# A change to a kernel

A Trainium2 kernel in raw Bass. Each change is traced through the code before it is run; then its result is given, and at the end why.

## The inputs

From the reference program:

~~~python
kernel_name = 'mk_flamingo_gated_d2_seqx_r4_cd7c8f'
~~~

The reference program's inputs, by name, type and shape:

~~~text
x: float32 [2, 1024, 256]
ctx_1024: float32 [2, 154, 256]
mask_BxS2_bk0: bool [2, 154]
g_xattn: float32 [2]
g_ffn: float32 [2]
L0_xattn_W: float32 [256, 256]
L0_xattn_b: float32 [256]
L0_ffn_Wg: float32 [8, 256, 1024]
L0_ffn_Wu: float32 [8, 256, 1024]
L0_ffn_Wd: float32 [8, 1024, 256]
L1_xattn_ln_gamma: float32 [256]
L1_xattn_ln_beta: float32 [256]
L1_xattn_Wq: float32 [256, 512]
L1_xattn_Wkv: float32 [256, 1024]
L1_xattn_Wout: float32 [512, 256]
L1_ffn_wg: float32 [256, 8]
L1_ffn_W: float32 [8, 256, 256]
L1_ffn_b: float32 [8, 256]
~~~

## The kernel

This version passes the check below. Parts that the changes do not touch are left out, as marked.

~~~python
import numpy as np
import concourse.bass as bass
from concourse import mybir
from contextlib import ExitStack
F32 = mybir.dt.float32
F32R = mybir.dt.float32r
BF16 = mybir.dt.bfloat16
U32 = mybir.dt.uint32
U8 = mybir.dt.uint8
ALU = mybir.AluOpType
ACT = mybir.ActivationFunctionType
AX = mybir.AxisListType
P = 128
EPS = 1e-5
MASKED = -2.0 ** 100
class Arena:
    def __init__(self, nc, start, end):
        self.nc, self.at, self.end = nc, start, end
    def take(self, name, shape, dt, size=4):
        n = size
        for d in shape[1:]:
            n *= d
        t = self.nc.alloc_sbuf_tensor_at(name, shape, dt, offset=self.at)
        self.at += -(-n // 32) * 32
        assert self.at <= self.end, (name, self.at, self.end)
        return t
class Steps:
    def __init__(self, sem):
        self.sem, self.base, self.n = sem, 0, 0
    def did(self, ins):
        ins.then_inc(self.sem, 1)
        self.n += 1
    def value(self):
        return self.base + self.n
    def round(self, trip, per_trip):
        self.base, self.n, self.per_trip = trip * per_trip, 0, per_trip
    def round_over(self):
        assert self.n == self.per_trip, (self.n, self.per_trip)
    def enter(self, trip, per_trip):
        self.start = self.base + self.n
        self.per_trip = per_trip
        self.base, self.n = trip * per_trip + self.start, 0
    def leave(self, trips):
        assert self.n == self.per_trip, (self.n, self.per_trip)
        self.base, self.n = self.start + trips * self.per_trip, 0
# ... lines 46 to 48 left out
def flamingo_kernel(nc, x, ctx, mask, g_xattn, g_ffn, W0, b0, Wg, Wu, Wd, gamma, beta, Wq, Wkv, Wout, wgate, We, be, out):
    B, S, D = x.shape
# ... lines 51 to 56 left out
    E = wgate.shape[1]
    T = B * S
    NT = T // P
    CT = 4
    CH = CT * P
    NC = NT // CT
# ... lines 63 to 65 left out
    FP = 2 * P
    NQ = NE0 * (F // FP)
    PAIRS = NC // 2
    GROUPS = PAIRS * NQ
# ... lines 70 to 77 left out
    SUM_BANK = {"g": 0, "u": 3}
    FORK_BANK = {"g": 1, "u": 4}
    TAIL_BANK = {"g": 2, "u": 5}
    DOWN_BANK = (6, 7)
    W_11, W_12, W_22, W_S1, W_S2, W_S3, W_S4 = range(7)
# ... lines 83 to 85 left out
    EARLY, LATE = range(CT - 2), range(CT - 2, CT)
    EARLY_T, LATE_T, LAST_LOGITS, LAST_LOC = 2, 1, (3, 1), 3
    WE_PS = (2, 0)
    DENSE_PS = (4, 6, 5, 7)
# ... lines 90 to 118 left out
    We_v = We.rearrange("e (k p) h -> e p k h", p=P)
    ROW = D + 4
    R_X, R_RSTD, R_SHIFT, R_GATE, R_TOKEN = slice(0, D), *(slice(D + i, D + i + 1) for i in range(4))
# ... lines 122 to 127 stand in the diff
        base = -(-nc.sbuf_base // 32) * 32
        end = nc.sbuf_usable_end // 32 * 32
        keep = Arena(nc, base, end)
        x_res = keep.take("x_res", [P, NT, D], F32)
        ident = keep.take("ident", [P, P], F32)
# ... lines 133 to 141 stand in the diff
        mhalf = keep.take("mhalf", [P, 8], F32)
        gammac = keep.take("gammac", [P, KB], F32)
        betac = keep.take("betac", [P, KB], F32)
        LANES = NC + 3
        LN_FRONT, LN_FRONT2, LN_ROUTE = range(NC, LANES)
        stats = [keep.take(f"stats{i}", [P, CT, 6], F32) for i in range(LANES)]
        mv = [keep.take(f"mv{i}", [P, CT, 2], F32) for i in range(LANES)]
# ... lines 149 to 175 left out
        BLOCKS = ("11", "12", "21", "22")
        st = Arena(nc, keep.at, sa.at)
        s11, s21 = st.take("s11", [P, CH], F32), st.take("s21", [P, CH], F32)
        half12 = {X: st.take(f"half12_{X}", [P, CH], F32) for X in "gu"}
        half22 = {X: st.take(f"half22_{X}", [P, CH], F32) for X in "gu"}
        hid = {h: st.take(f"hid{h}", [P, CH], F32) for h in BLOCKS[:2]}
# ... lines 182 to 188 stand in the diff
        xop_hi, xop_lo, xop_raw = [], [], []
        for p in range(PAIRS):
            xop_hi.append(sb.take(f"xop_hi{p}", [P, 7, CH], F32R))
            xop_raw.append(Arena(nc, sb.at, end).take(f"xop_raw{p}", [P, 7, CH], F32))
            xop_lo.append(sb.take(f"xop_lo{p}", [P, 7, CH], F32R))
        xop_end = sb.at
        w_at, w_hi, w_lo, w_raw, wd_hi, wd_lo = [], [], [], [], [], []
        for i in range(2):
            w_at.append(sb.at)
            w_hi.append(sb.take(f"w_hi{i}", [P, 2, 7, P], F32R))
            w_raw.append(Arena(nc, sb.at, end).take(f"w_raw{i}", [P, 2, 7, P], F32))
            w_lo.append(sb.take(f"w_lo{i}", [P, 2, 7, P], F32R))
            wd_hi.append(sb.take(f"wd_hi{i}", [P, 2, D], F32R))
            wd_lo.append(sb.take(f"wd_lo{i}", [P, 2, D], F32R))
        raw_at = sb.at
        raw_gu = [sb.take(f"raw_gu{i}", [P, 2, KB, FP], F32) for i in range(2)]
# ... lines 205 to 210 stand in the diff
        sw = Arena(nc, w_at[0], w_at[1])
        we_raw = [sw.take(f"we_raw{e}", [P, KB, D], F32) for e in range(E)]
        sk = Arena(nc, w_at[1], raw_at)
        k1T = sk.take("k1T", [P, HB, AK], F32)
        rt = {k: sk.take(f"rt_{k}", [P, CT, E], F32) for k in
              ("d", "e", "p", "top", "score", "one", "before", "m1", "m2")}
# ... lines 217 to 255 left out
        bank = [stack.enter_context(nc.psum_tensor(f"bank{i}", [P, 512], F32)) for i in range(8)]
        x_in = [sem(f"x_in{u}") for u in range(NC)]
        ctx_in, w0_in, small_in, wc_in, wout_in, we_in = (
            sem(n) for n in ("ctx_in", "w0_in", "small_in", "wc_in", "wout_in", "we_in"))
        consts_ready, slots_empty = sem("consts_ready"), sem("slots_empty")
        pool_steps, dve_steps = sem("pool_steps"), sem("dve_steps")
        prep_pe, prep_act, prep_dve = sem("prep_pe"), sem("prep_act"), sem("prep_dve")
        var_ready = [sem(f"var_ready{i}") for i in range(LANES)]
        rstd_ready = [sem(f"rstd_ready{i}") for i in range(LANES)]
        front_steps, ln4_steps, route_steps = sem("front_steps"), sem("ln4_steps"), sem("route_steps")
        a_ln1, a_xnT_ps, a_xnT, a_sc_ps, a_nmax, a_probs, a_pT_ps, a_pT, a_out_ps, a_res, a_ln2, a_x2T_ps = (
            sem(n) for n in ("a_ln1", "a_xnT_ps", "a_xnT", "a_sc_ps", "a_nmax", "a_probs", "a_pT_ps", "a_pT",
                             "a_out_ps", "a_res", "a_ln2", "a_x2T_ps"))
        x_raw_ready = sem("x_raw_ready")
# ... lines 270 to 276 stand in the diff
            {X: sem(f"{n}_{X}") for X in "gu"} for n in ("forked", "p5_kept", "u2_kept", "sum12", "sum22"))
        silu_ready, hid_ready, hi_ready, lo_ready = (
            {h: sem(f"{n}{h}") for h in BLOCKS} for n in ("silu_ready", "hid_ready", "hi_ready", "lo_ready"))
        down_ps, acc_added = sem("down_ps"), sem("acc_added")
        c_v = sem("c_v")
        c_prep_act = sem("c_prep_act")
        c_yT_ps, c_ln, c_xnT_ps, c_xnT, c_xn_lo, c_q_ps, c_q, c_x2 = (
            sem(n) for n in ("c_yT_ps", "c_ln", "c_xnT_ps", "c_xnT", "c_xn_lo", "c_q_ps", "c_q", "c_x2"))
        c_sim_ps, c_nmax, c_probs, c_rden, c_norm, c_pT_ps, c_pT_act, c_pT_dve, c_o_ps, c_o, c_out_ps, c_res = (
            sem(n) for n in ("c_sim_ps", "c_nmax", "c_probs", "c_rden", "c_norm", "c_pT_ps", "c_pT_act", "c_pT_dve",
                             "c_o_ps", "c_o", "c_out_ps", "c_res"))
        r_ln, r_xnT_ps, r_xnT, r_logit_ps, r_shift, r_exp, r_one, r_loc_ps, r_loc_read, r_x, r_slot, scattered = (
            sem(n) for n in ("r_ln", "r_xnT_ps", "r_xnT", "r_logit_ps", "r_shift", "r_exp", "r_one", "r_loc_ps",
                             "r_loc_read", "r_x", "r_slot", "scattered"))
        e_wT_ps, e_wT = sem("e_wT_ps"), sem("e_wT")
        e_x_in = [sem(f"e_x_in{e}") for e in range(E)]
        e_xn, e_xT_ps, e_xT, e_y_ps, e_base, e_y = (sem(n) for n in ("e_xn", "e_xT_ps", "e_xT", "e_y_ps", "e_base", "e_y"))
        late_ps, late_dve = sem("late_ps"), sem("late_dve")
        x_stored, stored = sem("x_stored"), sem("stored")
# ... lines 296 to 298 left out
        def inside(n):
            return 0 <= n < GROUPS
        def quarter(n):
            return n % PAIRS if n < 2 * PAIRS else n // PAIRS
        def pair(n):
            return n // PAIRS if n < 2 * PAIRS else n % PAIRS
        def groups_through(q):
# ... lines 306 to 311 stand in the diff
            alu.tensor_tensor(out=raw[:, to, :], in0=raw[:, a, :], in1=raw[:, b, :],
                              op=ALU.subtract).then_inc(x_sum_ready[p], 1)
        def x_first_sum(alu, eng, p):
# ... lines 315 to 326 left out
        def x_lo_out(alu, eng, p, i):
# ... lines 328 to 330 left out
            alu.tensor_tensor(out=xop_lo[p][:, s, :], in0=xop_raw[p][:, s, :],
                              in1=xop_hi[p][:, s, :].bitcast(F32), op=ALU.subtract).then_inc(x_lo_ready[p], 1)
        @block.sync
        def _(sp):
            for u in range(NC):
                sp.dma_start(x_res[:, u * CT:(u + 1) * CT, :], x_v[:, u * CT:(u + 1) * CT, :]).then_inc(x_in[u], 16)
                if u == 0:
                    sp.wait_ge(w0_in, 32)
            def load_weights(q):
# ... lines 340 to 351 stand in the diff
                                 empty_row[:].unsqueeze(1).to_broadcast([P, NT, ROW])).then_inc(slots_empty, 16)
# ... lines 353 to 362 stand in the diff
                sp.wait_ge(c_res, chunk * CT + n)
                sp.dma_start(out_v[:, ts, :], x_res[:, ts, :]).then_inc(x_stored, 16)
            sp.dma_start(Wouts[:], Wout.rearrange("(k p) n -> p k n", p=P)).then_inc(wout_in, 16)
            sp.dma_start(be_all[:].rearrange("p e d -> p (e d)"),
# ... lines 367 to 369 left out
            sp.wait_ge(scattered, 16 * (NT - len(LATE)))
            for e in range(E):
                sp.dma_start(xr[e][:], slots_v[e]).then_inc(e_x_in[e], 16)
            sp.wait_ge(x_stored, 16 * NC)
            for i in range(len(LATE)):
                t = NT - len(LATE) + i
                sp.wait_ge(c_res, NT + i + 1)
                sp.dma_start(out_v[:, t, :], x_res[:, t, :]).then_inc(x_stored, 16)
            sp.wait_ge(x_stored, 16 * (NC + len(LATE)))
            sp.wait_ge(stored, 16 * UNITS)
        @block.gpsimd
        def _(pool):
            steps = Steps(pool_steps)
            def wait_apart(s, value):
                if isinstance(value, int):
                    pool.wait_ge(s, value)
                else:
                    value = pool.to_reg(value)
                    pool.wait_ge(pool_steps, steps.value())
                    pool.wait_ge(s, value)
# ... lines 390 to 400 left out
            pool.wait_ge(pool_steps, steps.value())
            nc.gpsimd.affine_select(out=ident[:], in_=ident[:], compare_op=ALU.not_equal, fill=1.0, base=0,
                                    pattern=[[-1, P]], channel_multiplier=1)
            nc.gpsimd.affine_select(out=before[:], in_=before[:], compare_op=ALU.is_gt, fill=0.0, base=0,
                                    pattern=[[1, P]], channel_multiplier=-1).then_inc(consts_ready, 1)
            def power(lane, n, count, first=0):
                pool.wait_ge(var_ready[lane], count)
# ... lines 408 to 455 stand in the diff
                pool.wait_ge(consts_ready, 3)
                for n in range(PB):
                    if len(block_heads(n)) == 2:
                        edge = block_heads(n)[1] * KEYS - n * P
                        nc.gpsimd.affine_select(out=vmask[:, n, 0:1], in_=vmask[:, n, 0:1], compare_op=ALU.is_gt, fill=0.0,
                                                base=edge, pattern=[[0, 1]], channel_multiplier=-1)
                        ins = nc.gpsimd.affine_select(out=vmask[:, n, 1:2], in_=vmask[:, n, 1:2], compare_op=ALU.is_gt, fill=1.0,
                                                      base=edge, pattern=[[0, 1]], channel_multiplier=-1)
                ins.then_inc(consts_ready, 1)
            def keep_own_heads(b, groups):
                for g in groups:
                    of = P_BLOCKS[g]
                    pool.wait_ge(c_prep_act, C_VALUES + 3 * b + g + 1)
                    v = V1[:, b, of[0]:of[-1] + 1, :, :].rearrange("p n s d -> p (n s) d")
                    own = vmask[:, of[0]:of[-1] + 1, :].rearrange("p n s -> p (n s)")
                    nc.gpsimd.tensor_tensor(out=v, in0=v, in1=own.unsqueeze(2).to_broadcast([P, 2 * len(of), HD]),
# ... lines 472 to 491 stand in the diff
                    pool.wait_ge(c_rden, 2 * (c * CT + j) + half + 1)
                    nc.gpsimd.tensor_tensor(out=PC[j % 2][:, heads, :], in0=PC[j % 2][:, heads, :],
                                            in1=rdenC[j % 2][:, heads].unsqueeze(2).to_broadcast([P, HH, KEYS]),
                                            op=ALU.mult).then_inc(c_norm, 1)
            def scatter(r, of=range(CT), to=slot_c, src=rows):
# ... lines 497 to 508 left out
            def late_bias_rest():
                pool.wait_ge(consts_ready, 7)
                row = slice(LO, LO + 1)
                nc.gpsimd.tensor_tensor(out=be_hl[row, :], in0=be_all[row, :, :].rearrange("p e d -> p (e d)"),
                                        in1=be_hl[row, :].bitcast(F32), op=ALU.subtract).then_inc(consts_ready, 1)
# ... lines 514 to 538 left out
            def x_low(f):
                for k in range(KB):
                    pool.wait_ge(c_xnT, 2 * (KB * f + k) + 2)
                    nc.gpsimd.tensor_tensor(out=xnT_lo[:, k, :], in0=xnTc[:, k, :], in1=xnT_hi[:, k, :].bitcast(F32),
                                            op=ALU.subtract).then_inc(c_xn_lo, 1)
# ... lines 544 to 551 stand in the diff
            power(LN_FRONT, CT, 1)
            keep_own_heads(0, range(2))
            power(LN_FRONT2, CT, 1)
# ... lines 555 to 575 left out
        def _(act):
            act.dma_start(ctx_s[:], ctx_v).then_inc(ctx_in, 16)
            act.dma_start(W0s[:], W0.rearrange("(k p) e -> p k e", p=P)).then_inc(w0_in, 16)
# ... lines 579 to 604 left out
            def x_raw_out(u):
                p, to = u // 2, ((X_11, X_21), (X_T3, X_22))[u % 2]
# ... lines 607 to 643 left out
            def fork(n, X):
# ... lines 645 to 647 left out
                if n >= 1:
                    act.wait_ge((silu_ready if X == "g" else hid_ready)["21"], n)
                nc.scalar.copy(bank[FORK_BANK[X]][:], bank[SUM_BANK[X]][:]).then_inc(forked[X], 1)
            def keep_p5(n, X):
# ... lines 652 to 654 left out
                if n >= 1:
                    act.wait_ge(hid_ready["22"], n)
                nc.scalar.copy(half22[X][:], bank[TAIL_BANK[X]][:]).then_inc(p5_kept[X], 1)
            def keep_u2(n, X):
# ... lines 659 to 661 left out
                if n >= 1:
                    act.wait_ge(hid_ready["12"], n)
                nc.scalar.copy(half12[X][:], bank[FORK_BANK[X]][:]).then_inc(u2_kept[X], 1)
            def silu_psum(n, h, out, ps, signal):
# ... lines 666 to 668 left out
                if n >= 1:
                    act.wait_ge(hid_ready[h], n)
                nc.scalar.activation(out[:], ps[:], ACT.Silu).then_inc(silu_ready[h], 1)
            def silu_sum(n, h, half, signal):
                if not inside(n):
                    return
# ... lines 675 to 699 stand in the diff
                silu_psum(n, "21", s21, bank[FORK_BANK["g"]], p4_ps)
                if n == 0:
                    x_raw_out(3)
                if n == 1:
                    x_hi_rest(1)
                hi_part(n, "22")
                hi_part(n, "12")
            def xnT_out(f):
                for k in range(KB):
# ... lines 709 to 712 left out
                    nc.scalar.copy(xnT_hi[:, k, :], xnTc[:, k, :]).then_inc(c_xnT, 1)
# ... lines 714 to 842 left out
        def _(pe):
# ... lines 844 to 944 left out
            def three(ps, w, w_low, a, a_low, start=False):
                mm(ps, w, a, start=start, stop=False, skip_group_check=True)
                mm(ps, w, a_low, start=False, stop=False, skip_group_check=True)
                return mm(ps, w_low, a, start=False, stop=True, skip_group_check=True)
# ... lines 949 to 969 left out
            def product5(n, X):
                if not inside(n):
                    return
                if n >= 1:
                    pe.wait_ge(sum12[X], n)
                product(n, X, W_S1, X_T1, TAIL_BANK, True).then_inc(p5_ps[X], 1)
            def product6(n, X):
# ... lines 977 to 980 left out
                product(n, X, W_S2, X_T2, FORK_BANK).then_inc(p6_ps[X], 1)
            def product7(n, X):
# ... lines 983 to 985 left out
                product(n, X, W_S3, X_T3, FORK_BANK).then_inc(p7_ps[X], 1)
            def product3(n, X):
# ... lines 988 to 990 left out
                product(n, X, W_S4, X_22, TAIL_BANK).then_inc(p3_ps[X], 1)
            def product4(n, X):
                if not inside(n):
                    return
                pe.wait_ge(sum22[X], n + 1)
                product(n, X, W_22, X_T4, FORK_BANK).then_inc(p4_ps[X], 1)
            def down(n, part):
# ... lines 998 to 1018 stand in the diff
                        ins = tr(bank[banks[j // 2]][:, j % 2 * D + m * P:j % 2 * D + (m + 1) * P],
                                 sums[:, m, first + j * P:first + (j + 1) * P], ident[:])
                    if j % 2:
                        ins.then_inc(c_yT_ps, 1)
            pe.wait_ge(gu_ready, 1)
# ... lines 1024 to 1061 stand in the diff
                    ins = mm(bank[m][:, 0:AK], Wkvs[:, k, m * P:(m + 1) * P], ctxT[:, k, :], start=k == 0, stop=k == KB - 1)
                ins.then_inc(prep_pe, 1)
            def queries(f):
                pe.wait_ge(consts_ready, 6)
# ... lines 1066 to 1077 left out
            def wait_apart(s, value):
                if not isinstance(value, int):
                    value = pe.to_reg(value)
                pe.wait_ge(consts_ready, 1)
                pe.wait_ge(s, value)
# ... lines 1083 to 1140 left out
            def early_transposes():
                pe.wait_ge(r_ln, NC)
                for k in range(KB):
                    for j in EARLY:
                        at = (k * len(EARLY) + j) * P
                        ins = tr(bank[EARLY_T][:, at:at + P], xn4[:, j, k * P:(k + 1) * P], ident[:])
                    ins.then_inc(r_xnT_ps, 1)
            def late_transposes(i):
                pe.wait_ge(r_ln, NC + i + 1)
                for k in range(KB):
                    at = i * D + k * P
# ... lines 1152 to 1158 left out
            def locations(r, of=range(CT), part=0, ps=7):
                pe.wait_ge(r_one, r + part + 1)
                at, n = D + CT * E, len(of)
# ... lines 1162 to 1165 left out
            def chunk(c, front, route):
# ... lines 1167 to 1214 left out
                    transpose_chunk(xnC2, (0, 1), 0, c_xnT_ps)
                project(c, 3)
                if front:
# ... lines 1218 to 1224 stand in the diff
                    first, heads = n * P % KEYS, block_heads(n)
                    cols = slice(INNER + heads[0] * HD, INNER + (heads[-1] + 1) * HD)
                    for k in range(KB):
# ... lines 1228 to 1259 left out
            def dense(i):
# ... lines 1261 to 1270 left out
                ps, two = bank[DENSE_PS[i % n]][:], slice(2 * g * D, (2 * g + 2) * D)
# ... lines 1272 to 1320 left out
        def _(dve):
            steps = Steps(dve_steps)
            front, ln4, route = Steps(front_steps), Steps(ln4_steps), Steps(route_steps)
            def own(done=steps):
                dve.wait_ge(done.sem, done.value())
            def wait_apart(s, value):
                if isinstance(value, int):
                    dve.wait_ge(s, value)
                else:
                    value = dve.to_reg(value)
# ... lines 1331 to 1451 left out
            def sum_22(n, X):
                if not inside(n):
                    return
                dve.wait_ge(p7_ps[X], n + 1)
                dve.wait_ge(p5_kept[X], n + 1)
                nc.vector.tensor_tensor(out=half22[X][:], in0=bank[FORK_BANK[X]][:], in1=half22[X][:],
                                        op=ALU.add).then_inc(sum22[X], 1)
            def sum_12(n, X):
                if not inside(n):
                    return
                dve.wait_ge(p3_ps[X], n + 1)
                dve.wait_ge(u2_kept[X], n + 1)
                nc.vector.tensor_tensor(out=half12[X][:], in0=bank[TAIL_BANK[X]][:], in1=half12[X][:],
                                        op=ALU.add).then_inc(sum12[X], 1)
            def hid_psum(n, h, ps, s, signal):
                if not inside(n):
                    return
# ... lines 1469 to 1475 stand in the diff
                    return
# ... lines 1477 to 1503 stand in the diff
                sum_12(n, "g")
                if n == 0:
                    sum_22(n, "u")
                hid_psum(n, "11", bank[SUM_BANK["u"]], s11, p2_ps)
                if n > 0:
                    sum_22(n, "u")
# ... lines 1510 to 1512 left out
                hid_sum(n, "12", half12, sum12)
                hid_psum(n, "21", bank[FORK_BANK["u"]], s21, p4_ps)
                add_up(n - 1, 2)
                lo_part(n, "12")
                lo_part(n, "22")
                add_up(n - 1, 3)
# ... lines 1519 to 1527 stand in the diff
                    ins = nc.vector.scalar_tensor_tensor(out=x, in0=bank[banks[j // 2]][:, j % 2 * D:(j % 2 + 1) * D],
                                                         scalar=tg_ffn[:, 0:1], in1=x, op0=ALU.mult, op1=ALU.add)
                return ins
# ... lines 1531 to 1535 left out
            def front_variances2(f):
                wait_apart(front.sem, front.value())
# ... lines 1538 to 1588 left out
            def route_choice(r, of=range(CT), part=0):
# ... lines 1590 to 1605 left out
                nc.vector.tensor_copy(rt["before"][:, 0:len(of), :], chosen[:].unsqueeze(1).to_broadcast([P, len(of), E]))
# ... lines 1607 to 1615 left out
                to = rows_free(r)
# ... lines 1617 to 1619 left out
            def row_norms(r, of=range(CT)):
                ts = slice(of[0], of[-1] + 1)
                to = rows_free(r)
# ... lines 1623 to 1625 left out
            def route_places(r, of=range(CT), part=0, ps=7):
                dve.wait_ge(r_loc_ps, r + part + 1)
                at, ts = D + CT * E, slice(of[0], of[-1] + 1)
                nc.vector.tensor_tensor(out=rt["m1"][:, ts, :].rearrange("p j e -> p (j e)"), in0=bank[ps][:, at:at + len(of) * E],
                                        in1=rt["one"][:, ts, :].rearrange("p j e -> p (j e)"), op=ALU.mult).then_inc(r_loc_read, 1)
            def route_slots(r, of=range(CT)):
# ... lines 1632 to 1638 left out
                to = slot_last if r == NC - 1 else slot_c
# ... lines 1640 to 1651 left out
            def add_late_experts(i):
# ... lines 1653 to 1659 left out
                ps = bank[DENSE_PS[i % len(DENSE_PS)]]
# ... lines 1661 to 1824 left out
~~~

## The check

Each version is built for the chip and then run in the instruction-level simulator with its race detector on. The run must end, and the outputs must be finite and agree with the reference within bounds. A version can fail by a data race, a semaphore race, a deadlock, NaN or inf, wrong values, a read of memory that it has not written, or a refusal by the build. The simulator fills memory that was never written with NaN and refuses most reads of bytes that still belong to an earlier tile.

## Change 1, to the kernel above

~~~diff
--- before.py
+++ after.py
@@ -122,6 +122,7 @@
     slots = nc.dram_tensor("slots", [T, ROW], F32).ap()
     slots_v = slots.rearrange("(e k p) r -> e p k r", p=P, k=CAP // P)
     out_rows = out.rearrange("b s d -> (b s) d")
+    x_mid = nc.dram_tensor("x_mid", [P, NT, D], F32).ap()
     with ExitStack() as stack:
         def sem(name):
             return stack.enter_context(nc.semaphore(name))
@@ -133,9 +134,11 @@
         before = keep.take("before", [P, P], F32)
         ones = keep.take("ones", [P, P], F32)
         ones_r = keep.take("ones_r", [P, P], BF16, size=2)
+        a0_at = keep.at
         A0 = keep.take("A0", [P, KB, AK], F32)
         r0 = keep.take("r0", [1, AK], F32)
         V0 = keep.take("V0", [KH, 2 * B, D], F32)
+        v0_end = keep.at
         ctxT = keep.take("ctxT", [P, KB, AK], F32)
         graw = keep.take("graw", [P, 4], F32)
         tg = keep.take("tg", [P, 4], F32)
@@ -182,7 +185,23 @@
         hid_hi, hid_lo = [], []
         for i in range(2):
             hid_hi.append({h: st.take(f"hid_hi{h}_{i}", [P, CH], F32R) for h in BLOCKS})
+            if i == 0:
+                t3_at = st.at + 4 * CH * BLOCKS.index("12")
             hid_lo.append({h: st.take(f"hid_lo{h}_{i}", [P, CH], F32R) for h in BLOCKS})
+        sx = Arena(nc, base, base + 4 * NT * D)
+        sum_at = sx.at
+        wds_hi = sx.take("wds_hi", [P, 4, P], F32R)
+        wds_raw = Arena(nc, sx.at, end).take("wds_raw", [P, 4, P], F32)
+        wds_lo = sx.take("wds_lo", [P, 4, P], F32R)
+        t_hi, t_raw, t_lo = {}, {}, {}
+        for i in ("T1", "T2", "T4"):
+            t_hi[i] = sx.take(f"t_hi{i}", [P, CH], F32R)
+            t_raw[i] = Arena(nc, sx.at, end).take(f"t_raw{i}", [P, CH], F32)
+            t_lo[i] = sx.take(f"t_lo{i}", [P, CH], F32R)
+        t_hi["T3"], t_lo["T3"] = hid_hi[0]["12"], hid_lo[0]["12"]
+        t_raw["T3"] = Arena(nc, t3_at, end).take("t_rawT3", [P, CH], F32)
+        sm = Arena(nc, a0_at, v0_end)
+        m_acc = {i: sm.take(f"m_acc{i}", [P, CH], F32) for i in ("M1", "M5", "M6")}
         sb = Arena(nc, sa.at, end)
         acc = sb.take("acc", [P, KB, T], F32)
         xop_at = sb.at
@@ -205,6 +224,7 @@
         raw_d = [sb.take(f"raw_d{i}", [P, 2, D], F32) for i in range(2)]
         raw_end = sb.at
         hid.update({h: sb.take(f"hid{h}", [P, CH], F32) for h in BLOCKS[2:]})
+        m_acc["M7"] = sb.take("m_accM7", [P, CH], F32)
         pre = Arena(nc, raw_at, raw_end)
         Wkvs = pre.take("Wkvs", [P, KB, 2 * INNER], F32)
         Wqs = pre.take("Wqs", [P, KB, INNER], F32)
@@ -270,7 +290,11 @@
         x_sum_ready, x_hi_ready, x_lo_ready = (
             [sem(f"{n}{p}") for p in range(PAIRS)] for n in ("x_sum_ready", "x_hi_ready", "x_lo_ready"))
         raw_in = [sem(f"raw_in{i}") for i in range(2)]
-        w_steps, w_hi_ready, gu_ready, wd_hi_ready, wd_ready = (sem(n) for n in ("w_steps", "w_hi_ready", "gu_ready", "wd_hi_ready", "wd_ready"))
+        w_steps, gu_ready, wd_ready, wds_ready, t_ready = (sem(n) for n in ("w_steps", "gu_ready", "wd_ready", "wds_ready", "t_ready"))
+        x_kept, X_KEPT = w0_in, 32
+        t_hi_ready, T_HI = a_pT, 2 * NC
+        t_lo_ready, T_LO_READY = a_nmax, NC
+        joined, JOINED = x_lo_ready[1], 7
         p1_ps, p2_ps, p3_ps, p4_ps, p5_ps, p6_ps, p7_ps = (
             {X: sem(f"p{i}_ps_{X}") for X in "gu"} for i in range(1, 8))
         forked, p5_kept, u2_kept, sum12, sum22 = (
@@ -306,6 +330,18 @@
             return max(n for n in range(GROUPS) if quarter(n) <= q) + 1
         def first_of_pair(n):
             return n < 2 * PAIRS and quarter(n) == 0
+        def seven(n):
+            return inside(n) and pair(n) == 0 and 2 <= quarter(n) <= NQ - 2
+        def turns(n):
+            return len(M_ORDER) if seven(n) else 4
+        def turns_before(n):
+            return sum(turns(m) for m in range(n))
+        def sevens_before(n):
+            return sum(seven(m) for m in range(n))
+        def splits(n, h):
+            return n + 1 - (sevens_before(n + 1) if h == "12" else 0)
+        M_ORDER = ("M1", "M3", "M2", "M7", "M5", "M6", "M4")
+        T_ORDER = ("T3", "T1", "T2", "T4")
         X_ORDER = (X_11, X_T1, X_T2, X_21, X_T3, X_22, X_T4)
         def x_sum(alu, p, to, a, b):
             raw = xop_raw[p]
@@ -340,12 +376,17 @@
                 e, f = q // (NQ // NE0), q % (NQ // NE0)
                 if q >= 2:
                     sp.wait_ge(wd_ready, q - 1)
+                if q >= 4:
+                    sp.wait_ge(wds_ready, q - 3)
                 cols, blocks = slice(f * FP, (f + 1) * FP), slice(2 * f, 2 * f + 2)
                 sp.dma_start(raw_gu[q % 2][:, 0], Wg_v[e, :, :, cols]).then_inc(raw_in[q % 2], 16)
                 sp.dma_start(raw_gu[q % 2][:, 1], Wu_v[e, :, :, cols]).then_inc(raw_in[q % 2], 16)
                 sp.dma_start(raw_d[q % 2][:], Wd_v[e, :, blocks, :]).then_inc(raw_in[q % 2], 16)
             for q in range(NQ):
                 load_weights(q)
+                if q == 2:
+                    sp.wait_ge(a_ln2, NC)
+                    sp.dma_start(x_mid, x_res[:]).then_inc(x_kept, 16)
                 if q == 4:
                     sp.wait_ge(consts_ready, 2)
                     sp.dma_start(slots.rearrange("(n p) r -> p n r", p=P),
@@ -353,10 +394,13 @@
             sp.wait_ge(wd_ready, NQ)
             sp.dma_start(Wkvs[:], Wkv.rearrange("(k p) n -> p k n", p=P)).then_inc(wc_in, 16)
             sp.dma_start(Wqs[:], Wq.rearrange("(k p) n -> p k n", p=P)).then_inc(wc_in, 16)
-            sp.wait_ge(down_ps, 4 * (GROUPS - 2))
+            sp.wait_ge(down_ps, turns_before(GROUPS - 3))
+            for u in range(NC):
+                sp.dma_start(x_res[:, u * CT:(u + 1) * CT, :], x_mid[:, u * CT:(u + 1) * CT, :]).then_inc(x_in[u], 16)
+            sp.wait_ge(down_ps, turns_before(GROUPS - 2))
             for e in range(E):
                 sp.dma_start(we_raw[e][:], We_v[e]).then_inc(we_in, 16)
-            sp.wait_ge(acc_added, 4 * GROUPS)
+            sp.wait_ge(acc_added, turns_before(GROUPS))
             def residual_out(chunk):
                 n = CT if chunk < NC - 1 else len(EARLY)
                 ts = slice(chunk * CT, chunk * CT + n)
@@ -408,48 +452,97 @@
                 of = slice(first, first + n)
                 nc.gpsimd.tensor_tensor(out=rstd[lane][:, of], in0=ve[lane][:, of], in1=mhalf[:, of],
                                         op=ALU.pow).then_inc(rstd_ready[lane], 1)
-            def split(q):
-                split_hi(q)
-                split_lo(q)
+            split_steps = Steps(w_steps)
+            own_step = split_steps.did
+            def own_wait():
+                pool.wait_ge(w_steps, split_steps.value())
             def split_hi(q):
                 i = q % 2
-                r, d, hi, lo, s = raw_gu[i], raw_d[i], w_hi[i], w_lo[i], w_raw[i]
+                r, hi, s = raw_gu[i], w_hi[i], w_raw[i]
                 f0, f1 = slice(0, P), slice(P, 2 * P)
                 pool.wait_ge(raw_in[i], 48 * (q // 2 + 1))
                 if q >= 2:
                     pool.wait_ge(p4_ps["u"], groups_through(q - 2))
                 nc.gpsimd.tensor_tensor(out=s[:, :, W_S1], in0=r[:, :, 0, f1], in1=r[:, :, 1, f1], op=ALU.add)
-                nc.gpsimd.tensor_tensor(out=s[:, :, W_S3], in0=r[:, :, 0, f0], in1=r[:, :, 0, f1],
-                                        op=ALU.subtract).then_inc(w_steps, 1)
+                own_step(nc.gpsimd.tensor_tensor(out=s[:, :, W_S3], in0=r[:, :, 0, f0], in1=r[:, :, 0, f1], op=ALU.subtract))
                 nc.gpsimd.tensor_copy(hi[:, :, W_11:W_22], r[:, :, :, f0])
-                pool.wait_ge(w_steps, 3 * q + 1)
-                nc.gpsimd.tensor_tensor(out=s[:, :, W_S2], in0=s[:, :, W_S1], in1=r[:, :, 0, f0],
-                                        op=ALU.subtract).then_inc(w_steps, 1)
+                own_wait()
+                own_step(nc.gpsimd.tensor_tensor(out=s[:, :, W_S2], in0=s[:, :, W_S1], in1=r[:, :, 0, f0], op=ALU.subtract))
                 nc.gpsimd.tensor_copy(hi[:, :, W_22], r[:, :, 1, f1])
-                pool.wait_ge(w_steps, 3 * q + 2)
-                nc.gpsimd.tensor_tensor(out=s[:, :, W_S4], in0=r[:, :, 1, f0], in1=s[:, :, W_S2],
-                                        op=ALU.subtract).then_inc(w_steps, 1)
-                pool.wait_ge(w_steps, 3 * q + 3)
-                nc.gpsimd.tensor_copy(hi[:, :, W_S1:W_S4 + 1], s[:, :, W_S1:W_S4 + 1]).then_inc(w_hi_ready, 1)
+                own_wait()
+                own_step(nc.gpsimd.tensor_tensor(out=s[:, :, W_S4], in0=r[:, :, 1, f0], in1=s[:, :, W_S2], op=ALU.subtract))
+                own_wait()
+                own_step(nc.gpsimd.tensor_copy(hi[:, :, W_S1:W_S4 + 1], s[:, :, W_S1:W_S4 + 1]))
             def split_lo(q):
                 i = q % 2
-                r, d, hi, lo, s = raw_gu[i], raw_d[i], w_hi[i], w_lo[i], w_raw[i]
+                r, hi, lo, s = raw_gu[i], w_hi[i], w_lo[i], w_raw[i]
                 f0, f1 = slice(0, P), slice(P, 2 * P)
-                pool.wait_ge(w_hi_ready, q + 1)
+                own_wait()
                 nc.gpsimd.tensor_tensor(out=lo[:, :, W_S1:W_S4 + 1], in0=s[:, :, W_S1:W_S4 + 1],
                                         in1=hi[:, :, W_S1:W_S4 + 1].bitcast(F32), op=ALU.subtract)
                 nc.gpsimd.tensor_tensor(out=lo[:, :, W_11:W_22], in0=r[:, :, :, f0],
                                         in1=hi[:, :, W_11:W_22].bitcast(F32), op=ALU.subtract)
                 nc.gpsimd.tensor_tensor(out=lo[:, :, W_22], in0=r[:, :, 1, f1], in1=hi[:, :, W_22].bitcast(F32),
                                         op=ALU.subtract).then_inc(gu_ready, 1)
+            def split_down(q):
+                i = q % 2
+                d = raw_d[i]
                 if q >= 2:
-                    pool.wait_ge(down_ps, 4 * groups_through(q - 2))
+                    pool.wait_ge(down_ps, turns_before(groups_through(q - 2)))
                 if q == 4:
                     v_masks()
-                nc.gpsimd.tensor_copy(wd_hi[i][:], d[:]).then_inc(wd_hi_ready, 1)
-                pool.wait_ge(wd_hi_ready, q + 1)
+                own_step(nc.gpsimd.tensor_copy(wd_hi[i][:], d[:]))
+                own_wait()
                 nc.gpsimd.tensor_tensor(out=wd_lo[i][:], in0=d[:], in1=wd_hi[i][:].bitcast(F32),
                                         op=ALU.subtract).then_inc(wd_ready, 1)
+            def split_down_sums(q):
+                d, S1, S2, S3, S4 = raw_d[q % 2], 0, 1, 2, 3
+                f0, f1 = slice(0, P), slice(P, 2 * P)
+                if q == 2:
+                    pool.wait_ge(x_kept, X_KEPT + 16)
+                else:
+                    pool.wait_ge(down_ps, turns_before(PAIRS * (q - 1)) + M_ORDER.index("M6") + 1)
+                nc.gpsimd.tensor_tensor(out=wds_raw[:, S1], in0=d[:, 0, f1], in1=d[:, 1, f1], op=ALU.add)
+                own_step(nc.gpsimd.tensor_tensor(out=wds_raw[:, S3], in0=d[:, 0, f0], in1=d[:, 0, f1], op=ALU.subtract))
+                own_wait()
+                own_step(nc.gpsimd.tensor_tensor(out=wds_raw[:, S2], in0=wds_raw[:, S1], in1=d[:, 0, f0], op=ALU.subtract))
+                own_wait()
+                own_step(nc.gpsimd.tensor_tensor(out=wds_raw[:, S4], in0=d[:, 1, f0], in1=wds_raw[:, S2], op=ALU.subtract))
+                own_wait()
+                own_step(nc.gpsimd.tensor_copy(wds_hi[:], wds_raw[:]))
+                own_wait()
+                nc.gpsimd.tensor_tensor(out=wds_lo[:], in0=wds_raw[:], in1=wds_hi[:].bitcast(F32),
+                                        op=ALU.subtract).then_inc(wds_ready, 1)
+            def hid_sums(n):
+                k = len(T_ORDER) * sevens_before(n)
+                pool.wait_ge(down_ps, turns_before(n - 1))
+                pool.wait_ge(hid_ready["22"], n + 1)
+                pool.wait_ge(hid_ready["12"], n + 1)
+                nc.gpsimd.tensor_tensor(out=t_raw["T3"][:], in0=hid["22"][:], in1=hid["12"][:], op=ALU.subtract).then_inc(t_ready, 1)
+                nc.gpsimd.tensor_tensor(out=t_raw["T1"][:], in0=hid["12"][:], in1=hid["11"][:], op=ALU.subtract).then_inc(t_ready, 1)
+                pool.wait_ge(t_ready, k + 2)
+                nc.gpsimd.tensor_tensor(out=t_raw["T2"][:], in0=hid["22"][:], in1=t_raw["T1"][:], op=ALU.subtract).then_inc(t_ready, 1)
+                pool.wait_ge(t_ready, k + 3)
+                pool.wait_ge(hid_ready["21"], n + 1)
+                nc.gpsimd.tensor_tensor(out=t_raw["T4"][:], in0=hid["21"][:], in1=t_raw["T2"][:], op=ALU.subtract).then_inc(t_ready, 1)
+            def join_products(n):
+                c11, c12 = (acc[:, 0, t * CH:(t + 1) * CH] for t in range(2))
+                c21, c22 = (acc[:, 1, t * CH:(t + 1) * CH] for t in range(2))
+                m1, m5, m6, m7 = (m_acc[i][:] for i in ("M1", "M5", "M6", "M7"))
+                def add(to, a):
+                    return nc.gpsimd.tensor_tensor(out=to, in0=to, in1=a, op=ALU.add)
+                pool.wait_ge(acc_added, turns_before(n + 1))
+                own_step(add(m6, m1))
+                add(c11, m1)
+                own_wait()
+                add(m7, m6)
+                own_step(add(c12, m6))
+                own_wait()
+                add(c21, m7)
+                own_step(add(c22, m7))
+                own_wait()
+                add(c12, m5)
+                add(c22, m5).then_inc(joined, 1)
             def v_masks():
                 nc.gpsimd.memset(vmask[:, :, 0:1], 1.0)
                 nc.gpsimd.memset(vmask[:, :, 1:2], 0.0).then_inc(consts_ready, 1)
@@ -472,20 +565,31 @@
                                             op=ALU.mult).then_inc(c_v, 1)
             for u in range(NC):
                 power(u, CT, 1)
-            split(0)
+            split_hi(0)
+            split_lo(0)
+            split_down(0)
             power(0, CT, 2)
             nc.gpsimd.memset(empty_row[:, R_TOKEN].bitcast(U32), DROPPED).then_inc(consts_ready, 1)
             split_hi(1)
             power(1, CT, 2)
             pool.wait_ge(a_ln2, 2)
             split_lo(1)
+            split_down(1)
             power(2, CT, 2)
             power(3, CT, 2)
             x_sums(nc.gpsimd, pool, 1)
             for i in range(7):
                 x_lo_out(nc.gpsimd, pool, 1, i)
             for q in range(2, NQ):
-                split(q)
+                n = PAIRS * (q - 1)
+                if seven(n):
+                    split_down_sums(q - 1)
+                split_hi(q)
+                split_lo(q)
+                if seven(n):
+                    hid_sums(n)
+                split_down(q)
+            join_products(n)
             def normalise(c, j):
                 for half in range(2):
                     heads = slice(half * HH, (half + 1) * HH)
@@ -544,8 +648,8 @@
             pool.wait_ge(slots_empty, 16)
             pool.wait_ge(wc_in, 32)
             pool.wait_ge(hid_ready["21"], GROUPS)
-            pool.wait_ge(lo_ready["21"], GROUPS)
-            pool.wait_ge(down_ps, 4 * GROUPS - 4)
+            pool.wait_ge(lo_ready["21"], splits(GROUPS - 1, "21"))
+            pool.wait_ge(down_ps, turns_before(GROUPS - 1))
             nc.gpsimd.tensor_copy(Wq_hi[:], Wqs[:]).then_inc(consts_ready, 1)
             pool.wait_ge(consts_ready, 5)
             nc.gpsimd.tensor_tensor(out=Wq_lo[:], in0=Wqs[:], in1=Wq_hi[:].bitcast(F32), op=ALU.subtract).then_inc(consts_ready, 1)
@@ -675,25 +779,38 @@
                 act.wait_ge(signal["g"], n + 1)
                 nc.scalar.activation(half["g"][:], half["g"][:], ACT.Silu).then_inc(silu_ready[h], 1)
             def hi_part(n, h):
-                if not inside(n):
+                if not inside(n) or (seven(n) and h == "12"):
                     return
                 act.wait_ge(hid_ready[h], n + 1)
                 if n >= 2:
-                    act.wait_ge(down_ps, 4 * (n - 2) + (2 if h in ("12", "22") else 4))
+                    of = turns(n - 2) if seven(n - 2) or h in ("11", "21") else 2
+                    act.wait_ge(down_ps, turns_before(n - 2) + of)
                 nc.scalar.copy(hid_hi[n % 2][h][:], hid[h][:]).then_inc(hi_ready[h], 1)
+            def t_hi_part(n, i):
+                if not seven(n):
+                    return
+                act.wait_ge(t_ready, len(T_ORDER) * sevens_before(n) + T_ORDER.index(i) + 1)
+                nc.scalar.copy(t_hi[i][:], t_raw[i][:]).then_inc(t_hi_ready, 1)
             for n in range(GROUPS + 1):
                 fork(n, "g")
                 hi_part(n - 1, "11")
                 fork(n, "u")
                 if n == 0:
                     x_raw_out(2)
+                if seven(n - 1):
+                    hi_part(n - 1, "21")
+                    t_hi_part(n - 1, "T3")
                 keep_u2(n, "g")
-                hi_part(n - 1, "21")
+                if not seven(n - 1):
+                    hi_part(n - 1, "21")
+                t_hi_part(n - 1, "T1")
                 if n == 1:
                     x_hi_first(1)
                 keep_p5(n, "g")
                 keep_p5(n, "u")
+                t_hi_part(n - 1, "T2")
                 silu_psum(n, "11", s11, bank[SUM_BANK["g"]], p2_ps)
+                t_hi_part(n - 1, "T4")
                 keep_u2(n, "u")
                 silu_sum(n, "22", half22, sum22)
                 silu_sum(n, "12", half12, sum12)
@@ -998,21 +1115,42 @@
                 if not inside(n):
                     return
                 h = ("12", "22", "12", "22", "11", "21", "11", "21")[part]
-                turn, f = 4 * n + part // 2, part % 2
-                m = slice(turn % 2 * P, (turn % 2 + 1) * P)
+                turn, f = turns_before(n) + part // 2, part % 2
+                m = slice(part // 2 % 2 * P, (part // 2 % 2 + 1) * P)
                 i, j = quarter(n) % 2, n % 2
                 if pair(n) == 0 and part == 0:
                     pe.wait_ge(wd_ready, quarter(n) + 1)
                 if turn == 0:
                     pe.wait_ge(x_raw_ready, KB * NC)
                 if part in (0, 1):
-                    pe.wait_ge(lo_ready[h], n + 1)
+                    pe.wait_ge(lo_ready[h], splits(n, h))
                 elif f == 0 and turn >= 2:
                     pe.wait_ge(acc_added, turn - 1)
                 ins = three(bank[DOWN_BANK[turn % 2]][:], wd_hi[i][:, f, m], wd_lo[i][:, f, m],
                             hid_hi[j][h][:], hid_lo[j][h][:], f == 0)
                 if f == 1:
                     ins.then_inc(down_ps, 1)
+            def down_seven(n, m):
+                i, turn = quarter(n) % 2, turns_before(n) + M_ORDER.index(m)
+                whole_hi, whole_lo = wd_hi[i][:], wd_lo[i][:]
+                f0, f1 = slice(0, P), slice(P, 2 * P)
+                own, at = (hid_hi[n % 2], hid_lo[n % 2]), (t_hi, t_lo)
+                w, w_low, (hi, lo), h = {
+                    "M1": (whole_hi[:, 0, f0], whole_lo[:, 0, f0], own, "11"),
+                    "M2": (whole_hi[:, 1, f0], whole_lo[:, 1, f0], own, "21"),
+                    "M3": (wds_hi[:, 3], wds_lo[:, 3], own, "22"),
+                    "M4": (whole_hi[:, 1, f1], whole_lo[:, 1, f1], at, "T4"),
+                    "M5": (wds_hi[:, 0], wds_lo[:, 0], at, "T1"),
+                    "M6": (wds_hi[:, 1], wds_lo[:, 1], at, "T2"),
+                    "M7": (wds_hi[:, 2], wds_lo[:, 2], at, "T3")}[m]
+                if m == "M1":
+                    pe.wait_ge(wds_ready, sevens_before(n) + 1)
+                    pe.wait_ge(lo_ready["11"], splits(n, "11"))
+                elif m == "M6":
+                    pe.wait_ge(t_lo_ready, T_LO_READY + len(T_ORDER) * sevens_before(n) + T_ORDER.index("T2") + 1)
+                else:
+                    pe.wait_ge(acc_added, turn - 1)
+                three(bank[DOWN_BANK[turn % 2]][:], w, w_low, hi[h][:], lo[h][:], True).then_inc(down_ps, 1)
             def y_transposes(sums, first, banks):
                 for j in range(CT):
                     for m in range(KB):
@@ -1024,38 +1162,43 @@
             pe.wait_ge(x_hi_ready[0], 2)
             for X in "gu":
                 mm(bank[FORK_BANK[X]][:], w_hi[0][:, SIDE[X], W_S1, :], xop_hi[0][:, X_T1, :], start=True, stop=True)
+            def down_step(n, step):
+                if not seven(n):
+                    down(n, step)
+                elif step != 4:
+                    down_seven(n, M_ORDER[step if step < 4 else step - 1])
             for n in range(GROUPS + 2):
                 product1(n, "g")
                 product5(n, "u")
                 product5(n, "g")
                 product1(n, "u")
-                down(n - 2, 7)
+                down_step(n - 2, 7)
                 product6(n, "g")
                 product2(n, "g")
-                down(n - 1, 0)
+                down_step(n - 1, 0)
                 product2(n, "u")
-                down(n - 1, 1)
+                down_step(n - 1, 1)
                 if n == 0:
                     x2_transposes(NC - 2)
                 product7(n, "g")
                 product6(n, "u")
                 product3(n, "g")
-                down(n - 1, 2)
+                down_step(n - 1, 2)
                 product3(n, "u")
                 product7(n, "u")
-                down(n - 1, 3)
-                down(n - 1, 4)
+                down_step(n - 1, 3)
+                down_step(n - 1, 4)
                 product4(n, "g")
                 if n == 0:
                     x2_transposes(NC - 1)
-                down(n - 1, 5)
+                down_step(n - 1, 5)
                 product4(n, "u")
                 if n == GROUPS:
-                    pe.wait_ge(acc_added, 4 * (GROUPS - 1))
+                    pe.wait_ge(acc_added, turns_before(GROUPS - 1))
                     pe.wait_ge(hid_ready["21"], GROUPS)
                     pe.wait_ge(sum12["u"], GROUPS)
                     y_transposes(acc, 0, (4, 5))
-                down(n - 1, 6)
+                down_step(n - 1, 6)
             pe.wait_ge(wc_in, 32)
             for m in range(HB):
                 for k in range(KB):
@@ -1218,7 +1361,7 @@
                     pe.wait_ge(c_probs, 2 * CT * f)
                     queries(f)
                     scores_after_queries(f)
-            pe.wait_ge(acc_added, 4 * GROUPS)
+            pe.wait_ge(acc_added, turns_before(GROUPS))
             pe.wait_ge(c_prep_act, 2)
             def values(b, g):
                 for a, n in enumerate(P_BLOCKS[g]):
@@ -1469,7 +1612,7 @@
                 dve.wait_ge(signal["u"], n + 1)
                 dve.wait_ge(silu_ready[h], n + 1)
                 if n >= 1:
-                    dve.wait_ge(lo_ready[h], n)
+                    dve.wait_ge(lo_ready[h], splits(n - 1, h))
                 nc.vector.tensor_tensor(out=hid[h][:], in0=ps[:], in1=s[:], op=ALU.mult).then_inc(hid_ready[h], 1)
             def hid_sum(n, h, half, signal):
                 if not inside(n):
@@ -1477,27 +1620,44 @@
                 dve.wait_ge(signal["u"], n + 1)
                 dve.wait_ge(silu_ready[h], n + 1)
                 if n >= 1:
-                    dve.wait_ge(lo_ready[h], n)
+                    dve.wait_ge(lo_ready[h], splits(n - 1, h))
                 nc.vector.tensor_tensor(out=hid[h][:], in0=half["u"][:], in1=half["g"][:],
                                         op=ALU.mult).then_inc(hid_ready[h], 1)
             def lo_part(n, h):
                 if not inside(n):
                     return
-                dve.wait_ge(hi_ready[h], n + 1)
+                dve.wait_ge(hi_ready[h], splits(n, h))
                 nc.vector.tensor_tensor(out=hid_lo[n % 2][h][:], in0=hid[h][:], in1=hid_hi[n % 2][h][:].bitcast(F32),
                                         op=ALU.subtract).then_inc(lo_ready[h], 1)
+            def t_lo_part(n, i):
+                dve.wait_ge(t_hi_ready, T_HI + len(T_ORDER) * sevens_before(n) + T_ORDER.index(i) + 1)
+                nc.vector.tensor_tensor(out=t_lo[i][:], in0=t_raw[i][:], in1=t_hi[i][:].bitcast(F32),
+                                        op=ALU.subtract).then_inc(t_lo_ready, 1)
             def add_up(n, part):
                 if not inside(n):
                     return
-                turn = 4 * n + part
+                turn = turns_before(n) + part
                 m, chunk = part % 2, 2 * pair(n) + (1 if part < 2 else 0)
+                if n == GROUPS - 2 and part == 0:
+                    dve.wait_ge(joined, JOINED + 1)
                 dve.wait_ge(down_ps, turn + 1)
                 to, ps = acc[:, m, chunk * CH:(chunk + 1) * CH], bank[DOWN_BANK[turn % 2]][:]
                 if first_of_pair(n):
                     nc.vector.tensor_copy(to, ps).then_inc(acc_added, 1)
                 else:
                     nc.vector.tensor_tensor(out=to, in0=ps, in1=to, op=ALU.add).then_inc(acc_added, 1)
-            for n in range(GROUPS + 1):
+            def add_seven(n, m):
+                turn = turns_before(n) + M_ORDER.index(m)
+                own_block = {"M2": (0, 0), "M3": (0, 1), "M4": (1, 0)}
+                f, t = own_block.get(m, (0, 0))
+                to = acc[:, f, t * CH:(t + 1) * CH] if m in own_block else m_acc[m][:]
+                ps = bank[DOWN_BANK[turn % 2]][:]
+                dve.wait_ge(down_ps, turn + 1)
+                if m not in own_block and sevens_before(n) == 0:
+                    nc.vector.tensor_copy(to, ps).then_inc(acc_added, 1)
+                else:
+                    nc.vector.tensor_tensor(out=to, in0=ps, in1=to, op=ALU.add).then_inc(acc_added, 1)
+            def group(n):
                 sum_22(n, "g")
                 if n == 0:
                     ln2_normed(3)
@@ -1519,9 +1679,58 @@
                 lo_part(n, "11")
                 lo_part(n, "21")
                 add_up(n, 0)
+            def group_of_seven(n):
+                sum_22(n, "g")
+                sum_12(n, "g")
+                hid_psum(n, "11", bank[SUM_BANK["u"]], s11, p2_ps)
+                sum_22(n, "u")
+                add_up(n - 1, 1)
+                sum_12(n, "u")
+                hid_sum(n, "22", half22, sum22)
+                hid_sum(n, "12", half12, sum12)
+                hid_psum(n, "21", bank[FORK_BANK["u"]], s21, p4_ps)
+                add_up(n - 1, 2)
+                lo_part(n, "22")
+                lo_part(n, "11")
+                add_up(n - 1, 3)
+                lo_part(n, "21")
+                t_lo_part(n, "T3")
+                add_seven(n, "M1")
+            def group_behind_seven(n):
+                t_lo_part(n - 1, "T1")
+                sum_22(n, "g")
+                add_seven(n - 1, "M3")
+                sum_12(n, "g")
+                hid_psum(n, "11", bank[SUM_BANK["u"]], s11, p2_ps)
+                add_seven(n - 1, "M2")
+                sum_22(n, "u")
+                add_seven(n - 1, "M7")
+                t_lo_part(n - 1, "T2")
+                t_lo_part(n - 1, "T4")
+                sum_12(n, "u")
+                hid_sum(n, "22", half22, sum22)
+                hid_sum(n, "12", half12, sum12)
+                add_seven(n - 1, "M5")
+                hid_psum(n, "21", bank[FORK_BANK["u"]], s21, p4_ps)
+                add_seven(n - 1, "M6")
+                lo_part(n, "12")
+                lo_part(n, "22")
+                add_seven(n - 1, "M4")
+                lo_part(n, "11")
+                lo_part(n, "21")
+                add_up(n, 0)
+            for n in range(GROUPS + 1):
+                if seven(n):
+                    group_of_seven(n)
+                elif seven(n - 1):
+                    group_behind_seven(n)
+                else:
+                    group(n)
             def bc(v):
                 return v.unsqueeze(2).to_broadcast([P, v.shape[1], E])
             def add_experts(f, banks, of):
+                if of[0] == 0:
+                    dve.wait_ge(x_in[f], 32)
                 for j in of:
                     x = tiles(f * CT + j, 1)[0]
                     dve.wait_ge(c_yT_ps, 2 * f + j // 2 + 1)
~~~

### Trace

1. The hunks in diff order.
- DRAM `x_mid` is added.
- `a0_at`/`v0_end` bracket A0, r0 and V0.
- Arena `sx` over `x_res` holds wds_* and t_* tiles. T3 aliases hid_hi/lo[0]["12"], m_acc M1/M5/M6 sit over A0..V0, and M7 follows hid.
- Semaphores: `wds_ready` and `t_ready` are new. w0_in, a_pT, a_nmax and x_lo_ready[1] are reused with offsets.
- Helpers `seven`, `turns`, `turns_before`, `splits` are added.
- SP: weight loads also wait on wds_ready, x_res is stored to x_mid and reloaded.
- Pool: split is cut into parts, and `split_down_sums`, `hid_sums`, `join_products` are added.
- ACT: `t_hi_part`. PE: `down_seven`, `down_step`. DVE: `t_lo_part`, `add_seven` and two new group bodies. `add_experts` waits on x_in 32.

2. Sizes. `c11`, `c12`, `c21`, `c22` index acc rows 0 and 1, with D = KB*P = 256. The pair list and the literal `x_sums(nc.gpsimd, pool, 1)` fit NC = 4, PAIRS = 2, NT = 16. x_res is then 16*256*4 = 16384 bytes. wds_hi and wds_lo take 2048 each. t_hi and t_lo take 2048 each for three names, so 12288. The total is 16384, exactly the arena end, and the assertion `self.at <= self.end` holds.

3. Which groups are seven? `pair(n) == 0 and 2 <= quarter(n) <= NQ - 2`. For n < 4, quarters are 0 and 1. n=4 has quarter 2 and pair 0, so it is the first. The last is n = 2(NQ-2) = GROUPS-4. `turns_before(5)` = 16+7 = 23. The reload waits for `turns_before(GROUPS - 3)`, which covers all of group GROUPS-4, so the t and wds products are finished before x_res is written. That closes the reload against these products.

4. Is x_res saved before being overwritten? SP waits `a_ln2, NC` and then stores with `then_inc(x_kept, 16)`, taking w0_in from 32 to 48. The first writer in the arena, `split_down_sums(2)`, waits `X_KEPT + 16` = 48. The full increment means the DMA has landed, as the Trainium skill's DMA page states. The other users of x_res in left-out lines cannot be judged.

5. Does raw_d survive for the sums? `split_down_sums(2)` runs in the loop trip q=3 and reads raw_d[0]. SP loads q=4 into raw_d[0] only after `wds_ready, q - 3` = 1. For q=3 the next sums wait for turns_before(4)+6 = 22 turns, through M6 of group 4. M4, the seventh, uses wd and not wds. Closed.

6. Can the seven order hang? Take n=4, with turns 16 to 22. PE's M1 waits wds_ready 1 and lo_ready["11"]. M3, M2, M7, M5 and M4 wait acc_added = turn-1, two turns back. DVE adds M1 after t_lo T3, M3 after t_lo T1, M7 before t_lo T2. M6 (turn 21) waits for t_lo T2, which follows the M7 add (turn 19), so bank 7's reuse is covered. M5 at turn 20 waits for M2's add, which is after t_lo T1. M4 at turn 22 waits for M5's add, after t_lo T4. No cycle appears in the printed lines.

7. Are hid tiles overwritten while Pool reads them? In `group_behind_seven`, `t_lo_part(n - 1, "T2")` and `"T4"` come before `hid_sum(n, "22")`. T4's lo needs t_hi count 4, hence t_ready k+4, so T3, T1, T2 and T4 are complete. But `hid_psum(n, "11")` comes after t_lo T1 only; it needs T1's read of hid["11"], at t_ready k+2. That is met. hid["21"] is written later still. Closed for hid.

8. Are the t_raw tiles safe? `t_raw[i] = Arena(nc, sx.at, end).take(...)` is followed by `t_lo[i] = sx.take(...)` at the same sx.at. So t_raw["T1"] and t_lo["T1"] are the same bytes, and likewise T2 and T4. T3 likewise lies on hid_lo[0]["12"].
Pool's order in `hid_sums` is T3 (t_ready k+1), T1 (k+2), then T2 = `hid["22"] - t_raw["T1"]` after waiting k+2, signalling k+3. T4 reads t_raw["T2"] after k+3, signalling k+4.

9. What does DVE wait for before writing t_lo["T1"]? `t_hi_ready, T_HI + 4*sevens_before(n) + 2`. ACT's second increment comes from `t_hi_part(n, "T1")`, which waits `t_ready` k+2. At k+2 Pool's T2 subtraction may just be starting, and it reads those bytes until it signals k+3. Neither ACT nor DVE has waited for k+3.

10. Could another wait order it? For n=4, k=0, `group_behind_seven(5)` starts with `t_lo_part(4, "T1")`. DVE's preceding waits are on down_ps of M1 and t_hi T3. PE's M1 waits wds_ready, given by Pool before hid_sums, and lo_ready["11"]. wd_ready for q=3 comes from Pool's `split_down(3)` after hid_sums, but PE waits for it only at group 6. ACT's work between T3 and T1 is keep_u2(5,"g"), fed by PE products whose weights, split before hid_sums, carry no T2 signal. Nothing printed puts T2's end before the DVE write.

11. Timing. T2 on Pool is a two-input op over 512 elements; at about 2.6 cycles an element (Trainium skill, GPSIMD page) it lasts around 1.1 µs. ACT's copy of 512 takes around 0.6 µs and starts at the same k+2, so DVE's write can fall within the read.

12. The second pair: DVE writes t_lo["T2"] after t_hi count 3, that is t_ready k+3, while Pool's T4 reads t_raw["T2"] and signals k+4. The DVE operations in front (M3, M2 and M7 adds) depend on turns that do not need T4. It is unordered in the same way.

13. Remaining places. `join_products` waits acc_added through the last seven group, and DVE's `add_up(GROUPS-2, 0)` waits `joined` 8, after Pool's seven x_lo_out increments. Each add in the join has own_wait between dependent steps. `splits` counts omit "12" for seven groups, matching the skipped hi_part. These close.

14. Weighing: two write-after-read pairs between VectorE and Pool over aliased t_raw/t_lo bytes lack any ordering, first met at group 4. No earlier hang or refusal was found. The forecast is a data race.

Verdict before the run: it fails with a data race (chance of passing: 10 in 100).

### Result

The version failed with a data race.

~~~text
RaceCondition: Single-core race (core 0)
WRITE(t_loT1_148) without proper synchronization with prior op READ(t_rawT1_147) which is Pool instruction #106, but this WRITE is only synchronized with Pool instructions through #105.
Prior Instruction I-635 :  PL TensorTensor wait:S[t_ready]>=2 out=[dt.float32@t_rawT2_150_set:[[512, 128], [1, 512]]] in=[dt.float32@hid22_181_set:[[512, 128], [1, 512]], dt.float32@t_rawT1_147_set:[[512, 128], [1, 512]]] op=AluOpType.subtract  update:S[t_ready]++1
Current Instruction I-12927 : DVE TensorTensor wait:S[a_pT]>=10 out=[dt.float32r@t_loT1_148_set:[[512, 128], [1, 512]]] in=[dt.float32@t_rawT1_147_set:[[512, 128], [1, 512]], dt.float32@t_hiT1_146_set:[[512, 128], [1, 512]]] op=AluOpType.subtract  update:S[a_nmax]++1
~~~

## Trying a fix

Step 9 found it: `S[a_pT]>=10` admits the `t_loT1` write, I-12927, after `t_ready` 2, but Pool #106, I-635, still reads `t_rawT1` until 3. Step 12's T2 pair is the same slip. `t_lo_part` must wait for the next sum as well.

~~~diff
--- before.py
+++ after.py
@@ -1631,4 +1631,5 @@
                                         op=ALU.subtract).then_inc(lo_ready[h], 1)
             def t_lo_part(n, i):
+                dve.wait_ge(t_ready, len(T_ORDER) * sevens_before(n) + min(T_ORDER.index(i) + 2, len(T_ORDER)))
                 dve.wait_ge(t_hi_ready, T_HI + len(T_ORDER) * sevens_before(n) + T_ORDER.index(i) + 1)
                 nc.vector.tensor_tensor(out=t_lo[i][:], in0=t_raw[i][:], in1=t_hi[i][:].bitcast(F32),
~~~

T1's low part now waits for `t_ready` k+3 and T2's for k+4, so Pool's last reads of both raw tiles come first. T3 waits for k+2, T4 for k+4. All four sums need only `hid` blocks that VectorE wrote earlier, so no cycle appears. Counts and space stay unchanged. The left-out users of `x_res` and of A0 to V0, and the accuracy of the seven products, remain the risk of a hidden second fault. Chance of passing: 75 in 100.

The patched version passed the check.

The run confirms that ordering T1's write behind `t_ready` k+3 ends the race; the patched version was not run on a chip. The patch waits for more than needed: T3 has no later raw reader, and T4 is the last sum, whose end its `t_hi_ready` wait already covers. "Same slip" is wrong for T2, which a longer chain already orders, likely through a left-out wait. "Only `hid` blocks" omits `hid_sums`'s wait for `down_ps`, 12 at group 4; no cycle follows.

## Why change 1 failed

The deciding rule comes from the code and the message: an in-place write must be ordered after every reader of the raw bytes, not only after their producer. Before the change these shared tiles did not exist.

The values on a chip could be wrong: the Trainium skill's architecture page calls unsynchronized concurrent access to the same memory a real hazard. Pool's T2 sum could then take low parts for T1 (not run).

The trace in hindsight. Steps 8 and 9 decided it: the shared bytes, and the wait that reaches T1's write but not the T2 sum's read.

A false statement, harmless, is in step 10: of `wd_ready` for q=3, "PE waits for it only at group 6". With NQ at least 5, which the `if q == 4:` branches presuppose, group 6 is itself a seven. `down_step` sends it to `down_seven`, which has no `wd_ready` wait; M1 waits for `wds_ready` 2. No T2 ordering follows for group 4 either way.

Step 12 is false, and step 14 with it where it counts two unordered pairs. Step 12 leaves out `sum_22(5, "u")`, which stands in front of `t_lo_part(4, "T2")` and waits for `p7_ps["u"]`. Product 7 writes `bank[FORK_BANK["u"]]`, which ACT's `keep_u2(5, "u")` reads, so it has to follow that copy. Its wait is likely in left-out lines; the first kernel passed the race detector with the same pair.

ACT issues that copy after `t_hi_part(4, "T4")`, which waits for `t_ready` 4, so T4's read has ended before DVE writes `t_lo["T2"]`. The patched version's wait for k+4 only makes this explicit. Step 4 rested partly on left-out lines, as it said.

To carry over. When a tile is split in place over its own raw values, check that the overwriting write is ordered, by its own wait or through a chain of others, after every other reader of the raw tile, such as a later sum built from it, and not only after the copy that followed its producer.
